# A change to a kernel

A Trainium2 kernel in Tile for eight cores. Each change is traced through the code before it is run; then its result is given, and at the end why.

## The inputs

From the reference program:

~~~python
kernel_name = 'mk_seq_postln_d1_jaxref_r8_b71119'
~~~

The reference program's inputs, by name, type and shape, before any split over the cores:

~~~text
L0_attn_x: bfloat16 [4, 512, 128]
L0_attn_Wq: bfloat16 [128, 128]
L0_attn_Wk: bfloat16 [128, 128]
L0_attn_Wv: bfloat16 [128, 128]
L0_attn_Wg: bfloat16 [128, 128]
L0_attn_Wgk1: bfloat16 [128, 16]
L0_attn_Wgk2: bfloat16 [16, 128]
L0_attn_bgk2: bfloat16 [128]
L0_attn_gamma: bfloat16 [128]
L0_attn_beta: bfloat16 [128]
L0_attn_Wout: bfloat16 [128, 128]
L0_ffn_w1_w: bfloat16 [512, 128]
L0_ffn_w1_s: bfloat16 [512]
L0_ffn_w2_w: bfloat16 [512, 128]
L0_ffn_w2_s: bfloat16 [512]
L0_ffn_h1_w: bfloat16 [512, 512]
L0_ffn_h1_s: bfloat16 [512]
L0_ffn_h2_w: bfloat16 [512, 512]
L0_ffn_h2_s: bfloat16 [512]
L0_ffn_w3_w: bfloat16 [128, 512]
L0_ffn_w3_s: bfloat16 [128]
~~~

## The kernel

This version passes the check below.

~~~python
import ml_dtypes
import numpy as np
import concourse.bass as bass
from concourse import masks, mybir
from concourse.libnrt import CoreAddress, get_dma_mask_from_physical
from concourse.replica_groups import logical_to_physical_core_id
BF = mybir.dt.bfloat16
F32 = mybir.dt.float32
ACTF = mybir.ActivationFunctionType
ALU = mybir.AluOpType
GROUP = [list(range(8))]
def input_shard_spec():
    four = ("core_a", "core_b")
    spec = {"L0_attn_x": (four, None, None)}
    for w in ("w1", "w2"):
        spec["L0_ffn_%s_w" % w] = (four, None)
        spec["L0_ffn_%s_s" % w] = (four,)
    for w in ("h1", "h2"):
        spec["L0_ffn_%s_w" % w] = (four, "hbm")
        spec["L0_ffn_%s_s" % w] = (four,)
    spec["L0_ffn_w3_w"] = (None, four)
    return spec
def _constants():
    p = np.arange(128)
    head = p // 8
    eye = np.eye(128, dtype=np.float32)
    same = (head[:, None] == head[None, :]).astype(np.float32)
    later = (p[:, None] > p[None, :]).astype(np.float32)
    cols = dict(later=later, later_eye=later + eye, same=same, center=eye - 1.0 / 128, half=eye / 2, minus_half=-eye / 2)
    offsets, parts, at = {}, [], 0
    for name, a in cols.items():
        offsets[name] = (at, at + a.shape[1])
        at += a.shape[1]
        parts.append(a)
    table = np.concatenate(parts, axis=1).astype(ml_dtypes.bfloat16)
    masks = np.concatenate([np.zeros_like(same), same], axis=0).astype(ml_dtypes.bfloat16)
    return offsets, table, masks
def kernel(tc, ins, outs):
    nc = tc.nc
    out = outs[0][:]
    I = {k.replace("L0_", ""): v[:] for k, v in ins.items()}
    offsets, table_np, masks_np = _constants()
    first = float(ml_dtypes.bfloat16(0.996 * (128e-5) ** 0.5))
    second = float(ml_dtypes.bfloat16((128e-5 - first ** 2) ** 0.5))
    eps_parts = (first / 128, second / 128)
    table_d = nc.inline_tensor(table_np, name="const_table")
    masks_d = nc.inline_tensor(masks_np, name="const_masks")
    from contextlib import ExitStack
    ENG = mybir.EngineType
    with ExitStack() as ctx:
        sb = ctx.enter_context(tc.sbuf_pool(name="sb", bufs=1))
        ps = ctx.enter_context(tc.psum_pool(name="ps", bufs=1))
        def T(shape, dt=BF, name=None):
            return sb.tile(shape, dt, name=name)
        def bank(n, shape, dt=F32, name=None):
            return ps.tile(shape, dt, name=name, tag="bank%d" % n, bufs=1)
        pe, act, dve, pool, sp_ = nc.tensor, nc.scalar, nc.vector, nc.gpsimd, nc.sync
        WCOLS = 7 * 128
        H1, H2, W1, W2, W3 = 0, 256, 512, 640, 768
        every = T([128, 8, WCOLS], name="every")
        rest = [T([64, 8, 256], BF, name="rest%d" % h) for h in range(2)]
        sched = ctx.enter_context(ExitStack())
        sched.enter_context(tc.manual_schedule(engines={ENG.PE, ENG.DVE, ENG.Activation, ENG.Pool, ENG.SP}))
        pe_half = pe.snap(pe.partition_id() % 2)
        xt = T([128, 2, 2, 128], name="xt")
        tab = T([128, table_np.shape[1]], name="tab")
        mask = T([128, 128], name="mask")
        wgk1 = T([128, 128], name="wgk1")
        wgk2 = T([128, 128], name="wgk2")
        bmat = T([128, 128], name="bmat")
        wk, wq, wv, wg, wo = (T([128, 128], name=n) for n in ("wk", "wq", "wv", "wg", "wo"))
        wsh = T([128, WCOLS], name="wsh")
        srow = T([128, WCOLS], name="srow")
        gbt = T([128, 2], name="gbt")
        s3c = T([128, 1], name="s3c")
        zero = T([128, 512], BF, name="zero")
        dve.memset(wgk2[:], 0.0)
        dve.memset(wgk1[:], 0.0)
        dve.memset(zero[:], 0.0)
        dve.memset(bmat[:], 0.0)
        eye_t = T([128, 128], name="eye_t")
        pool.dma_start(out=wgk2[0:16, :], in_=I["attn_Wgk2"])
        pool.dma_start(out=bmat[0:1, :], in_=I["attn_bgk2"].unsqueeze(0))
        masks.make_identity(nc, eye_t[:])
        eye = eye_t[:]
        def row(src, at, times):
            r = src.unsqueeze(0).unsqueeze(1).to_broadcast((128, times, 128))
            return dict(out=srow[:, at:at + times * 128].rearrange("p (t c) -> p t c", t=times), in_=r)
        act.preload_act_table_set("natural_log_exp_and_others")
        act.dma_start(out=wgk1[:, 0:16], in_=I["attn_Wgk1"])
        sp_.dma_start(out=xt[:], in_=I["attn_x"][0].rearrange("(h p b) j -> p h b j", h=2, p=128, b=2))
        sp_.dma_start(out=wk[:], in_=I["attn_Wk"])
        sp_.dma_start(out=wv[:], in_=I["attn_Wv"])
        pool.dma_start(out=wq[:], in_=I["attn_Wq"])
        sp_.dma_start(out=wsh[:, H1:H1 + 256], in_=I["ffn_h1_w"])
        sp_.dma_start(out=wsh[:, H2:H2 + 256], in_=I["ffn_h2_w"])
        act.dma_start(**row(I["ffn_h1_s"], H1, 2))
        act.dma_start(**row(I["ffn_h2_s"], H2, 2))
        sp_.dma_start(out=wsh[:, W1:W1 + 128], in_=I["ffn_w1_w"])
        sp_.dma_start(out=wsh[:, W2:W2 + 128], in_=I["ffn_w2_w"])
        sp_.dma_start(out=wsh[:, W3:W3 + 128], in_=I["ffn_w3_w"])
        sp_.dma_start(out=s3c[:], in_=I["ffn_w3_s"].unsqueeze(1))
        sp_.dma_start(out=tab[:], in_=table_d[:, :])
        sp_.dma_start(out=wg[:], in_=I["attn_Wg"])
        sp_.dma_start(**row(I["ffn_w1_s"], W1, 1))
        sp_.dma_start(**row(I["ffn_w2_s"], W2, 1))
        sp_.dma_start(out=wo[:], in_=I["attn_Wout"])
        sp_.dma_start(out=gbt[:, 0:1], in_=I["attn_gamma"].unsqueeze(1))
        sp_.dma_start(out=gbt[:, 1:2], in_=I["attn_beta"].unsqueeze(1))
        def const(name):
            a, b = offsets[name]
            return tab[:, a:b]
        nones = T([128, 256], name="nones")
        meanc = T([128, 1], name="meanc")
        eps = T([128, 1], F32, name="eps")
        xo = T([128, 260], name="xo")
        xp_ = T([128, 256], name="xp_")
        gate = T([128, 257], F32, name="gate")
        cum = T([128, 257], F32, name="cum")
        dve.memset(nones[:], -1.0)
        dve.memset(meanc[:], 1.0 / 128)
        dve.memset(eps[:], 1e-5)
        nhalf = T([128, 2], F32, name="nhalf")
        epsc = T([128, 2], name="epsc")
        for n in range(2):
            dve.memset(epsc[:, n:n + 1], eps_parts[n])
        dve.memset(nhalf[:], -0.5)
        dve.memset(xo[:, 256:260], 0.0)
        dve.memset(gate[:, 256:257], 0.0)
        dve.memset(cum[:, 0:1], 1.0)
        for h in range(2):
            dve.memset(rest[h][:, 1:8, :], 0.0)
        warm = bank(7, [128, 512], F32, "warm")
        def heat(n, cols=512):
            for _ in range(n):
                pe.matmul(warm[:, 0:cols], zero[:, 0:128], zero[:, 0:cols], start=True, stop=True)
        heat(1)
        heat(1, 256)
        H = [slice(0, 128), slice(128, 256)]
        xo_ps = bank(4, [128, 256], BF, "xo_ps")
        for b in range(2):
            src = xt[:, bass.ds(pe_half, 1), 1 - b, :].rearrange("p o j -> p (o j)")
            pe.transpose(xo_ps[:, H[b]], src, eye)
        w1T_ps = bank(5, [128, 128], BF, "w1T_ps")
        pe.transpose(w1T_ps[:], wgk1[:], eye)
        xp_ps = bank(6, [128, 256], BF, "xp_ps")
        for b in range(2):
            pe.transpose(xp_ps[:, H[b]], xt[:, 0, 1 - b, :], eye)
        heat(1, 256)
        dve.tensor_copy(xo[:, 0:256], xo_ps[:])
        wgk1T = T([128, 128], name="wgk1T")
        act.mul(wgk1T[:], w1T_ps[:], -1.0)
        act.copy(xp_[:], xp_ps[:])
        own = xo[:, 0:256]
        own_e = xo[:, 128:256]
        own_o = xo[:, 0:128]
        own_shift = xo[:, 0:258].rearrange("p (s c) -> p s c", s=2)[:, :, 0:128]
        prev = [xp_[:, h] for h in H]
        wrepk = T([128, 8, 128], name="wrepk")
        wrepq = T([128, 8, 128], name="wrepq")
        for w, wr in ((wk, wrepk), (wq, wrepq)):
            pool.tensor_copy(
                wr[:].rearrange("i k (h v) -> i k h v", v=8),
                w[:].rearrange("i (h k) -> i k h", k=8).unsqueeze(3).to_broadcast((128, 8, 16, 8)),
            )
        pid = pool.partition_id()
        pool.dma_start(out=mask[:], in_=masks_d[bass.ds((pid % 2) * 128, 128), :])
        w12_ps = bank(5, [128, 128], F32, "w12_ps")
        pe.matmul(w12_ps[:], wgk1T[:], wgk2[:], start=True, stop=True)
        w12 = T([128, 128], name="w12")
        dve.tensor_copy(w12[:], w12_ps[:])
        w12r = T([128, 128], name="w12r")
        dve.tensor_tensor(w12r[:], w12_ps[:], w12[:], ALU.subtract)
        y_ps = bank(3, [128, 256], F32, "y_ps")
        pe.matmul(y_ps[:], bmat[:], nones[:], start=True, stop=False)
        v_ps = bank(4, [128, 256], F32, "v_ps")
        pe.matmul(v_ps[:], wv[:], own, start=True, stop=True)
        pe.matmul(y_ps[:], w12[:], own, start=False, stop=False)
        pe.matmul(y_ps[:], w12r[:], own, start=False, stop=True)
        vv = T([128, 2, 128], name="vv")
        act.copy(vv[:].rearrange("p b t -> p (b t)"), v_ps[:])
        krO, krE = [], []
        def krep(lst, at, cols, name):
            t = bank(at, [128, 4, 128], F32, name)
            g = len(lst)
            for n in range(4):
                pe.matmul(t[:, n, :], wrepk[:, 4 * g + n, :], cols, start=True, stop=True)
            lst.append(t)
        kv_o = T([128, 8, 128], name="kv_o")
        kv_e = T([128, 8, 128], name="kv_e")
        vge = T([128, 128], name="vge")
        def kvmul(dst, src, g, v):
            dve.tensor_tensor(dst[:, 4 * g:4 * g + 4], src[g][:], v.unsqueeze(1).to_broadcast((128, 4, 128)), ALU.mult)
        krep(krO, 0, own_o, "krO")
        yp_ps = bank(5, [128, 2, 128], F32, "yp_ps")
        for b in range(2):
            pe.matmul(yp_ps[:, b, :], nones[:, 0:128], bmat[:], start=True, stop=False)
            pe.matmul(yp_ps[:, b, :], prev[b], w12[:], start=False, stop=False)
            pe.matmul(yp_ps[:, b, :], prev[b], w12r[:], start=False, stop=True)
        ypf = yp_ps[:].rearrange("p b c -> p (b c)")
        krep(krO, 1, own_o, "krO")
        krep(krE, 2, own_e, "krE")
        a_own = T([128, 256], F32, name="a_own")
        e_own = T([128, 256], F32, name="e_own")
        l_own = T([128, 256], F32, name="l_own")
        sp = T([128, 256], F32, name="sp")
        for h in H:
            act.activation(a_own[:, h], y_ps[:, h], ACTF.Abs)
        for h in H:
            act.activation(e_own[:, h], a_own[:, h], ACTF.Exp, scale=-1.0)
        for h in H:
            act.activation(l_own[:, h], e_own[:, h], ACTF.Ln, bias=1.0)
        kvmul(kv_o, krO, 0, vv[:, 0, :])
        for h in H:
            dve.scalar_tensor_tensor(sp[:, h], y_ps[:, h], 0.0, l_own[:, h], ALU.max, ALU.add)
        a_prev = T([128, 256], F32, name="a_prev")
        e_prev = T([128, 256], F32, name="e_prev")
        l_prev = T([128, 256], BF, name="l_prev")
        r_prev = T([128, 256], BF, name="r_prev")
        act.activation(a_prev[:], ypf, ACTF.Abs)
        act.activation(gate[:, H[0]], sp[:, H[0]], ACTF.Exp, scale=-1.0 / 16)
        act.activation(gate[:, H[1]], sp[:, H[1]], ACTF.Exp, scale=-1.0 / 16)
        kvmul(kv_o, krO, 1, vv[:, 0, :])
        dve.tensor_tensor(vge[:], vv[:, 1, :], gate[:, 0:128], ALU.mult)
        pair = T([128, 128], F32, name="pair")
        dve.tensor_tensor(pair[:], gate[:, 0:128], gate[:, 128:256], ALU.mult)
        qr = T([128, 8, 2, 128], name="qr")
        qp = {}
        def qrep(g):
            qp[g] = bank(g % 2, [128, 2, 2, 128], F32, "qp")
            for n in range(2):
                pe.matmul(qp[g][:, n], wrepq[:, 2 * g + n, :], own_shift, start=True, stop=True)
        def qcopy(g):
            act.copy(qr[:, 2 * g:2 * g + 2].rearrange("p k b t -> p (k b t)"), qp[g][:].rearrange("p k b t -> p (k b t)"))
        def qgate(g):
            pool.tensor_tensor(
                qr[:, 2 * g:2 * g + 2, 1, :], qr[:, 2 * g:2 * g + 2, 1, :],
                gate[:, 129:257].unsqueeze(1).to_broadcast((128, 2, 128)), ALU.mult,
            )
        wog = T([128, 128], name="wog")
        wob = T([128, 128], name="wob")
        gbf = T([128, 2], F32, name="gbf")
        wt_ps = bank(4, [128, WCOLS], BF, "wt_ps")
        mine = T([128, WCOLS], name="mine")
        qrep(0)
        krep(krE, 3, own_e, "krE")
        qrep(1)
        u_ps = []
        def ustart(g):
            u_ps.append(bank((6, 2)[g], [128, 4, 128], F32, "u_ps"))
            pe.matmul(u_ps[g][:], eye, kv_o[:, 4 * g:4 * g + 4], start=True, stop=False)
        def uend(g):
            pe.matmul(u_ps[g][:], eye, kv_e[:, 4 * g:4 * g + 4], start=False, stop=True)
        ustart(0)
        for n in range(6):
            pe.transpose(wt_ps[:, n * 128:(n + 1) * 128], wsh[:, n * 128:(n + 1) * 128], eye)
        qcopy(0)
        act.activation(e_prev[:], a_prev[:], ACTF.Exp, scale=-1.0)
        act.activation(r_prev[:], ypf, ACTF.Relu)
        act.activation(l_prev[:], e_prev[:], ACTF.Ln, bias=1.0)
        qcopy(1)
        qgate(0)
        s3f = T([128, 1], F32, name="s3f")
        s3_eye = T([128, 128], name="s3_eye")
        s3_mean = T([128, 128], name="s3_mean")
        pool.tensor_copy(s3f[:], s3c[:])
        pool.tensor_scalar(s3_eye[:], eye, s3f[:], None, ALU.mult)
        pool.tensor_scalar(s3_mean[:], nones[:, 0:128], s3f[:], 1.0 / 128, ALU.mult, ALU.mult)
        pool.tensor_copy(gbf[:], gbt[:])
        qgate(1)
        kvmul(kv_e, krE, 0, vge[:])
        kvmul(kv_e, krE, 1, vge[:])
        kvp_ps = bank(7, [128, 2, 2, 128], F32, "kvp_ps")
        for b in range(2):
            pe.matmul(kvp_ps[:, 0, b, :], prev[b], wk[:], start=True, stop=True)
            pe.matmul(kvp_ps[:, 1, b, :], prev[b], wv[:], start=True, stop=True)
        qrep(2)
        uend(0)
        w3_ps = bank(3, [128, 128], F32, "w3_ps")
        dl_ps = bank(5, [128, 2, 128], F32, "dl_ps")
        for b, first in ((0, "later"), (1, "later_eye")):
            for n, part in enumerate((r_prev, l_prev)):
                pe.matmul(dl_ps[:, b, :], const(first), part[:, 0:128], start=n == 0, stop=False)
                pe.matmul(dl_ps[:, b, :], const("later"), part[:, 128:256], start=False, stop=n == 1)
        ustart(1)
        uend(1)
        pe.matmul(w3_ps[:], wsh[:, W3:W3 + 128], s3_eye[:], start=True, stop=False)
        pe.matmul(w3_ps[:], wsh[:, W3:W3 + 128], s3_mean[:], start=False, stop=True)
        qrep(3)
        decay = T([128, 256], F32, name="decay")
        qcopy(2)
        act.activation(decay[:], dl_ps[:].rearrange("p b c -> p (b c)"), ACTF.Exp, scale=-1.0 / 16)
        kprev = T([128, 2, 128], name="kprev")
        act.copy(kprev[:].rearrange("p b c -> p (b c)"), kvp_ps[:, 0].rearrange("p b c -> p (b c)"))
        act.copy(mine[:, W3:W3 + 128], w3_ps[:])
        qcopy(3)
        qgate(2)
        send = ctx.enter_context(ExitStack())
        cc = send.enter_context(tc.collective(replica_groups=GROUP, shared_outs=[every[:]], sems=1))
        qgate(3)
        S = T([128, 8, 128], name="S")
        prod = T([128, 8, 2, 128], name="prod")
        def scan(k):
            dve.tensor_tensor_scan(S[:, k, :], pair[:], u_ps[k // 4][:, k % 4, :], 0.0, ALU.mult, ALU.add)
        def prods(k, n):
            dve.tensor_tensor(
                prod[:, k:k + n], S[:, k:k + n].unsqueeze(2).to_broadcast((128, n, 2, 128)), qr[:, k:k + n], ALU.mult,
            )
        o_ps = bank(7, [128, 260], F32, "o_ps")
        o_shift = o_ps[:, 0:258].rearrange("p (s c) -> p s c", s=2)[:, :, 0:128]
        def sums(k, n, last=False):
            for kk in range(k, k + n):
                pe.matmul(o_shift, const("center"), prod[:, kk], start=False, stop=last and kk == k + n - 1)
        for k in range(3):
            scan(k)
        vhat = T([128, 2, 128], name="vhat")
        dve.tensor_tensor(vhat[:].rearrange("p b c -> p (b c)"), kvp_ps[:, 1].rearrange("p b c -> p (b c)"), decay[:], ALU.mult)
        scan(3)
        dve.tensor_tensor(mine[:, 0:W3], wt_ps[:, 0:W3], srow[:, 0:W3], ALU.mult)
        g_ps = bank(5, [128, 256], F32, "g_ps")
        pe.matmul(g_ps[:], wg[:], own, start=True, stop=True)
        a_g = T([128, 256], BF, name="a_g")
        g_sb = T([128, 256], BF, name="g_sb")
        e_g = T([128, 256], F32, name="e_g")
        l_g = T([128, 256], BF, name="l_g")
        sig = T([128, 256], F32, name="sig")
        sg = T([128, 256], BF, name="sg")
        st_ps = bank(0, [128, 128], F32, "st_ps")
        for b in range(2):
            pe.matmul(st_ps[:], kprev[:, b, :], vhat[:, b, :], start=b == 0, stop=b == 1)
        q_ps = bank(1, [128, 3, 128], F32, "q_ps")
        pe.matmul(q_ps[:, 0:2, :], wq[:], own, start=True, stop=True)
        pe.matmul(q_ps[:, 2, :], wk[:], own_e, start=True, stop=True)
        woT_ps = bank(4, [128, 128], BF, "woT_ps")
        pe.transpose(woT_ps[:], wo[:], eye)
        qq = T([128, 3, 128], name="qq")
        woT = T([128, 128], name="woT")
        rr = T([128, 256], name="rr")
        a0 = T([128, 128], name="a0")
        act.copy(g_sb[:], g_ps[:])
        act.copy(qq[:], q_ps[:])
        act.activation(a_g[:], g_sb[:], ACTF.Abs)
        act.copy(woT[:], woT_ps[:])
        act.activation(e_g[:], a_g[:], ACTF.Exp, scale=-1.0)
        st_bd = T([128, 128], BF, name="st_bd")
        dve.tensor_tensor(st_bd[:], st_ps[:], mask[:], ALU.mult)
        prods(0, 4)
        dve.tensor_tensor_scan(cum[:, 1:129], pair[:], zero[:, 0:128], 1.0, ALU.mult, ALU.add)
        scan(4)
        scan(5)
        scan(6)
        prods(4, 2)
        scan(7)
        prods(6, 1)
        prods(7, 1)
        pe.matmul(o_ps[:], eye, zero[:, 0:260], start=True, stop=False)
        r_ps = bank(3, [128, 256], F32, "r_ps")
        pe.matmul(r_ps[:], st_bd[:], qq[:, 0:2, :].rearrange("p b t -> p (b t)"), start=True, stop=True)
        qk = T([128, 128], name="qk")
        pool.tensor_tensor(qk[:], qq[:, 2, :], qq[:, 1, :], ALU.mult)
        (recv,) = cc.sems
        inc = cc.remote_dma_broadcast_einops(every[:], mine[:], remote_sem=recv, repeat="R p f -> S p R f")
        cc.wait_inc(recv, inc, acquire=[every[:]])
        send.close()
        pool.tensor_tensor(cum[:, 129:257], gate[:, 128:256], cum[:, 0:128], ALU.mult)
        sums(0, 4)
        a0_ps = bank(0, [128, 128], F32, "a0_ps")
        pe.matmul(a0_ps[:], const("same"), qk[:], start=True, stop=True)
        woc_ps = bank(4, [128, 128], F32, "woc_ps")
        pe.matmul(woc_ps[:], woT[:], const("center"), start=True, stop=True)
        act.copy(rr[:], r_ps[:])
        act.activation(l_g[:], e_g[:], ACTF.Ln, bias=1.0)
        act.copy(a0[:], a0_ps[:])
        act.activation(wob[:], woc_ps[:], ACTF.Copy, scale=gbf[:, 1:2])
        sg_ps = bank(5, [128, 256], F32, "sg_ps")
        pe.matmul(sg_ps[:], const("half"), a_g[:], start=True, stop=False)
        pe.matmul(sg_ps[:], const("minus_half"), g_sb[:], start=False, stop=False)
        pe.matmul(sg_ps[:], eye, l_g[:], start=False, stop=True)
        act.activation(sig[:], sg_ps[:], ACTF.Exp, scale=-1.0)
        act.activation(wog[:], woc_ps[:], ACTF.Copy, scale=gbf[:, 0:1])
        cr = T([128, 256], name="cr")
        dv = T([128, 128], name="dv")
        pool.tensor_tensor(cr[:], rr[:], cum[:, 1:257], ALU.mult)
        pool.tensor_tensor(dv[:], a0[:], vv[:, 1, :], ALU.mult)
        pool.tensor_tensor(sg[:], g_sb[:], sig[:], ALU.mult)
        sums(4, 2)
        xc_ps = bank(6, [128, 2, 128], F32, "xc_ps")
        pe.matmul(o_ps[:, 0:256], const("center"), cr[:], start=False, stop=False)
        sums(6, 1)
        pe.matmul(o_ps[:, 128:256], const("center"), dv[:], start=False, stop=False)
        sums(7, 1, True)
        junk = bank(2, [128, 512], F32, "junk")
        def keep_warm(n, cols=512):
            for _ in range(n):
                pe.matmul(junk[:, 0:cols], zero[:, 0:128], zero[:, 0:cols], start=True, stop=True)
        xres = T([128, 2, 128], F32, name="xres")
        for b in range(2):
            pe.matmul(xc_ps[:, b, :], xo[:, H[b]], const("center"), start=True, stop=False)
            pe.matmul(xc_ps[:, b, :], sg[:, H[b]], wob[:], start=False, stop=True)
        sq = T([128, 256], BF, name="sq")
        act.activation(sq[:], o_ps[:, 0:256], ACTF.Square)
        m = T([128, 256], BF, name="m")
        dve.tensor_tensor(m[:], o_ps[:, 0:256], sg[:], ALU.mult)
        dve.tensor_copy(xres[:].rearrange("p b j -> p (b j)"), xc_ps[:].rearrange("p b j -> p (b j)"))
        var_ps = bank(0, [128, 2], F32, "var_ps")
        a_ps = bank(1, [128, 2, 128], F32, "a_ps")
        for b in range(2):
            pe.matmul(var_ps[:, b:b + 1], sq[:, H[b]], meanc[:], start=True, stop=True)
        for b in range(2):
            pe.matmul(a_ps[:, b, :], m[:, H[b]], wog[:], start=True, stop=True)
        lnv = T([128, 2], F32, name="lnv")
        rstd = T([128, 2], F32, name="rstd")
        act.activation(lnv[:], var_ps[:], ACTF.Ln, bias=eps[:])
        act.activation(rstd[:], lnv[:], ACTF.Exp, scale=-0.5)
        xp = T([128, 2, 128], BF, name="xp")
        xsq = T([128, 2, 128], F32, name="xsq")
        ss1 = T([128, 2], F32, name="ss1")
        ln1 = T([128, 2], F32, name="ln1")
        rs1 = T([128, 2], F32, name="rs1")
        for b in range(2):
            dve.scalar_tensor_tensor(xp[:, b, :], a_ps[:, b, :], rstd[:, b:b + 1], xres[:, b, :], ALU.mult, ALU.add)
        for b in range(2):
            act.activation(xsq[:, b, :], xp[:, b, :], ACTF.Square, scale=128.0 ** -0.5, accum_out=ss1[:, b:b + 1])
        act.activation(ln1[:], ss1[:], ACTF.Ln, bias=eps[:])
        act.activation(rs1[:], ln1[:], ACTF.Exp, scale=-0.5)
        act.preload_act_table_set("silu_and_others")
        x1 = T([128, 2, 128], BF, name="x1")
        x1T_ps = [bank(n, [128, 128], BF, "x1T_ps") for n in (5, 7)]
        x1T = T([128, 256], BF, name="x1T")
        keep_warm(6)
        for b in range(2):
            dve.tensor_scalar(x1[:, b, :], xp[:, b, :], rs1[:, b:b + 1], None, ALU.mult)
            pe.transpose(x1T_ps[b][:], x1[:, b, :], eye)
        for b in range(2):
            dve.tensor_copy(
                x1T[:].rearrange("j (h b p) -> j h b p", h=2, b=2)[:, :, 1 - b, :], x1T_ps[b][:].rearrange("j (h p) -> j h p", h=2),
            )
        def wslot(rank, at):
            return every[:, rank, at:at + 128]
        hid = [[T([128, 4, 128], name="hid%d%d" % (n, b)) for b in range(2)] for n in range(3)]
        th = T([128, 2, 4, 128], name="th")
        at1 = [[(0, 2), (3, 4)], [(5, 7), (1, 6)]]
        for b in range(2):
            for q in range(2):
                p1 = bank(at1[b][q][0], [128, 2, 128], F32, "p1")
                p2 = bank(at1[b][q][1], [128, 2, 128], F32, "p2")
                for w, p, at in ((0, p1, W1), (1, p2, W2)):
                    for n in range(2):
                        pe.matmul(p[:, n, :], wslot(2 * (2 * q + n) + w, at), x1T[:, H[b]], start=True, stop=True)
                act.activation(th[:, b, 2 * q:2 * q + 2, :], p1[:], ACTF.Silu)
                dve.tensor_tensor(hid[0][b][:, 2 * q:2 * q + 2, :], th[:, b, 2 * q:2 * q + 2, :], p2[:], ALU.mult)
        act.preload_act_table_set("gelu_and_others")
        at2 = {(1, 0): (0, 3), (1, 1): (5, 1), (2, 0): (2, 4), (2, 1): (7, 6)}
        def layer(n, b, at):
            for q in range(2):
                acc = bank(at2[n, b][q], [128, 2, 128], F32, "acc%d%d" % (n, b))
                for o in range(2):
                    ob = 2 * q + o
                    for ib in range(4):
                        pe.matmul(acc[:, o, :], wslot(2 * ob + ib // 2, at + 128 * (ib % 2)), hid[n - 1][b][:, ib, :], start=ib == 0, stop=ib == 3)
                act.activation(hid[n][b][:, 2 * q:2 * q + 2, :], acc[:], ACTF.Gelu)
        layer(1, 0, H1)
        layer(1, 1, H1)
        layer(2, 0, H2)
        layer(2, 1, H2)
        cc = send.enter_context(tc.collective(replica_groups=GROUP, shared_outs=[r[:] for r in rest], sems=2))
        ysq = T([128, 130], F32, name="ysq")
        ss2 = T([128, 2], F32, name="ss2")
        rs2 = T([128, 2], F32, name="rs2")
        fin = [T([128, 128], BF, name="fin%d" % h) for h in range(2)]
        y3 = [bank(n, [128, 130], F32, "y3") for n in (0, 5)]
        for b in range(2):
            pe.matmul(y3[b][:, 128:130], nones[:, 0:128], epsc[:], start=True, stop=True)
            pe.matmul(y3[b][:, 0:128], x1T[:, H[b]], eye, start=True, stop=False)
            for ib in range(4):
                pe.matmul(y3[b][:, 0:128], hid[2][b][:, ib, :], wslot(2 * ib, W3), start=False, stop=ib == 3)
            act.activation(ysq[:], y3[b][:], ACTF.Square, scale=128.0 ** -0.5, accum_out=ss2[:, b:b + 1])
            pool.tensor_tensor(rs2[:, b:b + 1], ss2[:, b:b + 1], nhalf[:, 0:1], ALU.pow)
            dve.tensor_scalar(fin[b][:], y3[b][:, 0:128], rs2[:, b:b + 1], None, ALU.mult)
        rows = out.rearrange("a (h p b) j -> p (a h) (b j)", h=2, p=128, b=2)
        for arm in tc.SwitchCoreId(engines=[mybir.EngineType.Pool], n=128):
            rank = arm.logical % 8
            base = arm.logical - rank
            phys = [logical_to_physical_core_id(base + r, 0) for r in range(8)]
            dst = CoreAddress.from_physical(phys[0])
            mask_of = [get_dma_mask_from_physical(c, phys[0]) for c in phys]
            if rank:
                for h in range(2):
                    for b in range(2):
                        cc.remote_dma(
                            rest[h][:, rank, b * 128:b * 128 + 128], fin[h][64 * b:64 * b + 64, :], remote_sem=cc.sems[h],
                            pid=dst.pnc, routing_id=dst.rid, dma_engine_mask=mask_of[rank],
                        )
            else:
                total = 2 * sum(bin(mk).count("1") for mk in mask_of[1:])
                cc.wait_entry_barrier(synchronizes=[r[:] for r in rest])
                for h in range(2):
                    cc.wait_inc(cc.sems[h], total, acquire=[rest[h][:]])
        send.close()
        for h in range(2):
            nc.sync.dma_start(out=rows[64 * h:64 * h + 64, 0, :].rearrange("p (b j) -> b p j", b=2), in_=fin[h][:])
        for h in range(2):
            nc.sync.dma_start(out=rows[64 * h:64 * h + 64, 1:8, :], in_=rest[h][:, 1:8, :])
        sched.close()
~~~

## The check

Each version is built for the chip and then run in the instruction-level simulator with its race detector on. The run must end, and the outputs must be finite and agree with the reference within bounds. A version can fail by a data race, a semaphore race, a deadlock, NaN or inf, wrong values, a read of memory that it has not written, or a refusal by the build. The simulator fills memory that was never written with NaN and refuses most reads of bytes that still belong to an earlier tile. Tile gives a tile its slot at its first write; tiles of one tag take their slots in the order in which the code first writes them, while other ready work may be reordered; a deadlock over slots is found when the kernel is built.

## Change 1, to the kernel above

~~~diff
--- before.py
+++ after.py
@@ -96,10 +96,10 @@
         sp_.dma_start(out=wsh[:, H2:H2 + 256], in_=I["ffn_h2_w"])
         act.dma_start(**row(I["ffn_h1_s"], H1, 2))
         act.dma_start(**row(I["ffn_h2_s"], H2, 2))
+        sp_.dma_start(out=s3c[:], in_=I["ffn_w3_s"].unsqueeze(1))
         sp_.dma_start(out=wsh[:, W1:W1 + 128], in_=I["ffn_w1_w"])
         sp_.dma_start(out=wsh[:, W2:W2 + 128], in_=I["ffn_w2_w"])
         sp_.dma_start(out=wsh[:, W3:W3 + 128], in_=I["ffn_w3_w"])
-        sp_.dma_start(out=s3c[:], in_=I["ffn_w3_s"].unsqueeze(1))
         sp_.dma_start(out=tab[:], in_=table_d[:, :])
         sp_.dma_start(out=wg[:], in_=I["attn_Wg"])
         sp_.dma_start(**row(I["ffn_w1_s"], W1, 1))
@@ -221,9 +221,14 @@
         act.activation(gate[:, H[0]], sp[:, H[0]], ACTF.Exp, scale=-1.0 / 16)
         act.activation(gate[:, H[1]], sp[:, H[1]], ACTF.Exp, scale=-1.0 / 16)
         kvmul(kv_o, krO, 1, vv[:, 0, :])
-        dve.tensor_tensor(vge[:], vv[:, 1, :], gate[:, 0:128], ALU.mult)
         pair = T([128, 128], F32, name="pair")
-        dve.tensor_tensor(pair[:], gate[:, 0:128], gate[:, 128:256], ALU.mult)
+        s3f = T([128, 1], F32, name="s3f")
+        s3_eye = T([128, 128], name="s3_eye")
+        s3_mean = T([128, 128], name="s3_mean")
+        pool.tensor_copy(s3f[:], s3c[:])
+        pool.tensor_scalar(s3_eye[:], eye, s3f[:], None, ALU.mult)
+        pool.tensor_tensor(vge[:], vv[:, 1, :], gate[:, 0:128], ALU.mult)
+        pool.tensor_tensor(pair[:], gate[:, 0:128], gate[:, 128:256], ALU.mult)
         qr = T([128, 8, 2, 128], name="qr")
         qp = {}
         def qrep(g):
@@ -260,11 +265,6 @@
         act.activation(l_prev[:], e_prev[:], ACTF.Ln, bias=1.0)
         qcopy(1)
         qgate(0)
-        s3f = T([128, 1], F32, name="s3f")
-        s3_eye = T([128, 128], name="s3_eye")
-        s3_mean = T([128, 128], name="s3_mean")
-        pool.tensor_copy(s3f[:], s3c[:])
-        pool.tensor_scalar(s3_eye[:], eye, s3f[:], None, ALU.mult)
         pool.tensor_scalar(s3_mean[:], nones[:, 0:128], s3f[:], 1.0 / 128, ALU.mult, ALU.mult)
         pool.tensor_copy(gbf[:], gbt[:])
         qgate(1)
@@ -274,30 +274,35 @@
         for b in range(2):
             pe.matmul(kvp_ps[:, 0, b, :], prev[b], wk[:], start=True, stop=True)
             pe.matmul(kvp_ps[:, 1, b, :], prev[b], wv[:], start=True, stop=True)
-        qrep(2)
         uend(0)
-        w3_ps = bank(3, [128, 128], F32, "w3_ps")
         dl_ps = bank(5, [128, 2, 128], F32, "dl_ps")
         for b, first in ((0, "later"), (1, "later_eye")):
             for n, part in enumerate((r_prev, l_prev)):
                 pe.matmul(dl_ps[:, b, :], const(first), part[:, 0:128], start=n == 0, stop=False)
                 pe.matmul(dl_ps[:, b, :], const("later"), part[:, 128:256], start=False, stop=n == 1)
+        qrep(2)
         ustart(1)
         uend(1)
+        q_ps = bank(3, [128, 3, 128], F32, "q_ps")
+        pe.matmul(q_ps[:, 0:2, :], wq[:], own, start=True, stop=True)
+        pe.matmul(q_ps[:, 2, :], wk[:], own_e, start=True, stop=True)
+        w3_ps = bank(5, [128, 128], F32, "w3_ps")
         pe.matmul(w3_ps[:], wsh[:, W3:W3 + 128], s3_eye[:], start=True, stop=False)
         pe.matmul(w3_ps[:], wsh[:, W3:W3 + 128], s3_mean[:], start=False, stop=True)
         qrep(3)
-        decay = T([128, 256], F32, name="decay")
+        kvsb = T([128, 2, 2, 128], name="kvsb")
+        act.copy(kvsb[:], kvp_ps[:])
+        decay = T([128, 2, 128], F32, name="decay")
+        act.activation(decay[:], dl_ps[:], ACTF.Exp, scale=-1.0 / 16)
         qcopy(2)
-        act.activation(decay[:], dl_ps[:].rearrange("p b c -> p (b c)"), ACTF.Exp, scale=-1.0 / 16)
-        kprev = T([128, 2, 128], name="kprev")
-        act.copy(kprev[:].rearrange("p b c -> p (b c)"), kvp_ps[:, 0].rearrange("p b c -> p (b c)"))
+        qq = T([128, 3, 128], name="qq")
+        act.copy(qq[:], q_ps[:])
         act.copy(mine[:, W3:W3 + 128], w3_ps[:])
-        qcopy(3)
+        vhat = T([128, 2, 128], name="vhat")
+        pool.tensor_tensor(vhat[:], kvsb[:, 1], decay[:], ALU.mult)
         qgate(2)
-        send = ctx.enter_context(ExitStack())
-        cc = send.enter_context(tc.collective(replica_groups=GROUP, shared_outs=[every[:]], sems=1))
-        qgate(3)
+        qk = T([128, 128], name="qk")
+        pool.tensor_tensor(qk[:], qq[:, 2, :], qq[:, 1, :], ALU.mult)
         S = T([128, 8, 128], name="S")
         prod = T([128, 8, 2, 128], name="prod")
         def scan(k):
@@ -311,13 +316,9 @@
         def sums(k, n, last=False):
             for kk in range(k, k + n):
                 pe.matmul(o_shift, const("center"), prod[:, kk], start=False, stop=last and kk == k + n - 1)
-        for k in range(3):
+        for k in range(4):
             scan(k)
-        vhat = T([128, 2, 128], name="vhat")
-        dve.tensor_tensor(vhat[:].rearrange("p b c -> p (b c)"), kvp_ps[:, 1].rearrange("p b c -> p (b c)"), decay[:], ALU.mult)
-        scan(3)
-        dve.tensor_tensor(mine[:, 0:W3], wt_ps[:, 0:W3], srow[:, 0:W3], ALU.mult)
-        g_ps = bank(5, [128, 256], F32, "g_ps")
+        g_ps = bank(6, [128, 256], F32, "g_ps")
         pe.matmul(g_ps[:], wg[:], own, start=True, stop=True)
         a_g = T([128, 256], BF, name="a_g")
         g_sb = T([128, 256], BF, name="g_sb")
@@ -325,70 +326,68 @@
         l_g = T([128, 256], BF, name="l_g")
         sig = T([128, 256], F32, name="sig")
         sg = T([128, 256], BF, name="sg")
-        st_ps = bank(0, [128, 128], F32, "st_ps")
-        for b in range(2):
-            pe.matmul(st_ps[:], kprev[:, b, :], vhat[:, b, :], start=b == 0, stop=b == 1)
-        q_ps = bank(1, [128, 3, 128], F32, "q_ps")
-        pe.matmul(q_ps[:, 0:2, :], wq[:], own, start=True, stop=True)
-        pe.matmul(q_ps[:, 2, :], wk[:], own_e, start=True, stop=True)
-        woT_ps = bank(4, [128, 128], BF, "woT_ps")
-        pe.transpose(woT_ps[:], wo[:], eye)
-        qq = T([128, 3, 128], name="qq")
         woT = T([128, 128], name="woT")
         rr = T([128, 256], name="rr")
         a0 = T([128, 128], name="a0")
         act.copy(g_sb[:], g_ps[:])
-        act.copy(qq[:], q_ps[:])
+        qcopy(3)
         act.activation(a_g[:], g_sb[:], ACTF.Abs)
-        act.copy(woT[:], woT_ps[:])
-        act.activation(e_g[:], a_g[:], ACTF.Exp, scale=-1.0)
+        dve.tensor_tensor_scan(cum[:, 1:129], pair[:], zero[:, 0:128], 1.0, ALU.mult, ALU.add)
+        send = ctx.enter_context(ExitStack())
+        cc = send.enter_context(tc.collective(replica_groups=GROUP, shared_outs=[every[:]], sems=1))
+        pool.tensor_tensor(cum[:, 129:257], gate[:, 128:256], cum[:, 0:128], ALU.mult)
+        qgate(3)
+        prods(0, 4)
+        dve.tensor_tensor(mine[:, 0:W3], wt_ps[:, 0:W3], srow[:, 0:W3], ALU.mult)
         st_bd = T([128, 128], BF, name="st_bd")
+        st_ps = bank(4, [128, 128], F32, "st_ps")
+        woT_ps = bank(0, [128, 128], BF, "woT_ps")
+        pe.transpose(woT_ps[:], wo[:], eye)
+        pe.matmul(o_ps[:], eye, zero[:, 0:260], start=True, stop=False)
+        sums(0, 4)
+        for b in range(2):
+            pe.matmul(st_ps[:], kvsb[:, 0, b, :], vhat[:, b, :], start=b == 0, stop=b == 1)
+        scan(4)
         dve.tensor_tensor(st_bd[:], st_ps[:], mask[:], ALU.mult)
-        prods(0, 4)
-        dve.tensor_tensor_scan(cum[:, 1:129], pair[:], zero[:, 0:128], 1.0, ALU.mult, ALU.add)
-        scan(4)
         scan(5)
         scan(6)
         prods(4, 2)
         scan(7)
         prods(6, 1)
         prods(7, 1)
-        pe.matmul(o_ps[:], eye, zero[:, 0:260], start=True, stop=False)
-        r_ps = bank(3, [128, 256], F32, "r_ps")
+        a0_ps = bank(3, [128, 128], F32, "a0_ps")
+        pe.matmul(a0_ps[:], const("same"), qk[:], start=True, stop=True)
+        r_ps = bank(1, [128, 256], F32, "r_ps")
         pe.matmul(r_ps[:], st_bd[:], qq[:, 0:2, :].rearrange("p b t -> p (b t)"), start=True, stop=True)
-        qk = T([128, 128], name="qk")
-        pool.tensor_tensor(qk[:], qq[:, 2, :], qq[:, 1, :], ALU.mult)
         (recv,) = cc.sems
         inc = cc.remote_dma_broadcast_einops(every[:], mine[:], remote_sem=recv, repeat="R p f -> S p R f")
         cc.wait_inc(recv, inc, acquire=[every[:]])
         send.close()
-        pool.tensor_tensor(cum[:, 129:257], gate[:, 128:256], cum[:, 0:128], ALU.mult)
-        sums(0, 4)
-        a0_ps = bank(0, [128, 128], F32, "a0_ps")
-        pe.matmul(a0_ps[:], const("same"), qk[:], start=True, stop=True)
-        woc_ps = bank(4, [128, 128], F32, "woc_ps")
+        act.copy(woT[:], woT_ps[:])
+        act.activation(e_g[:], a_g[:], ACTF.Exp, scale=-1.0)
+        act.copy(a0[:], a0_ps[:])
+        act.activation(l_g[:], e_g[:], ACTF.Ln, bias=1.0)
+        act.copy(rr[:], r_ps[:])
+        woc_ps = bank(0, [128, 128], F32, "woc_ps")
         pe.matmul(woc_ps[:], woT[:], const("center"), start=True, stop=True)
-        act.copy(rr[:], r_ps[:])
-        act.activation(l_g[:], e_g[:], ACTF.Ln, bias=1.0)
-        act.copy(a0[:], a0_ps[:])
-        act.activation(wob[:], woc_ps[:], ACTF.Copy, scale=gbf[:, 1:2])
         sg_ps = bank(5, [128, 256], F32, "sg_ps")
         pe.matmul(sg_ps[:], const("half"), a_g[:], start=True, stop=False)
         pe.matmul(sg_ps[:], const("minus_half"), g_sb[:], start=False, stop=False)
         pe.matmul(sg_ps[:], eye, l_g[:], start=False, stop=True)
         act.activation(sig[:], sg_ps[:], ACTF.Exp, scale=-1.0)
+        act.activation(wob[:], woc_ps[:], ACTF.Copy, scale=gbf[:, 1:2])
         act.activation(wog[:], woc_ps[:], ACTF.Copy, scale=gbf[:, 0:1])
         cr = T([128, 256], name="cr")
         dv = T([128, 128], name="dv")
+        pool.tensor_tensor(dv[:], a0[:], vv[:, 1, :], ALU.mult)
         pool.tensor_tensor(cr[:], rr[:], cum[:, 1:257], ALU.mult)
-        pool.tensor_tensor(dv[:], a0[:], vv[:, 1, :], ALU.mult)
         pool.tensor_tensor(sg[:], g_sb[:], sig[:], ALU.mult)
         sums(4, 2)
+        pe.matmul(o_ps[:, 128:256], const("center"), dv[:], start=False, stop=False)
+        sums(6, 1)
+        pe.matmul(o_ps[:, 0:256], const("center"), cr[:], start=False, stop=False)
+        sums(7, 1, True)
         xc_ps = bank(6, [128, 2, 128], F32, "xc_ps")
-        pe.matmul(o_ps[:, 0:256], const("center"), cr[:], start=False, stop=False)
-        sums(6, 1)
-        pe.matmul(o_ps[:, 128:256], const("center"), dv[:], start=False, stop=False)
-        sums(7, 1, True)
         junk = bank(2, [128, 512], F32, "junk")
         def keep_warm(n, cols=512):
             for _ in range(n):
@@ -402,7 +401,7 @@
         m = T([128, 256], BF, name="m")
         dve.tensor_tensor(m[:], o_ps[:, 0:256], sg[:], ALU.mult)
         dve.tensor_copy(xres[:].rearrange("p b j -> p (b j)"), xc_ps[:].rearrange("p b j -> p (b j)"))
-        var_ps = bank(0, [128, 2], F32, "var_ps")
+        var_ps = bank(3, [128, 2], F32, "var_ps")
         a_ps = bank(1, [128, 2, 128], F32, "a_ps")
         for b in range(2):
             pe.matmul(var_ps[:, b:b + 1], sq[:, H[b]], meanc[:], start=True, stop=True)
~~~

### Trace

1. The hunks in order.
   - The `s3c` load moves ahead of the `W1` load on the SP queue.
   - `vge` and `pair` move from DVE to Pool, behind `s3f` and `s3_eye`, which are hoisted; `s3_mean` stays after `qgate(0)`.
   - `qrep(2)` goes after the `dl_ps` matmuls. `q_ps` moves from bank 1 to bank 3, and `w3_ps` from bank 3 to bank 5.
   - `kvsb` [128,2,2,128] replaces `kprev`. `decay` becomes 3-D, and `vhat` and an early `qk` run on Pool.
   - Four scans run in a row, and `g_ps` moves from bank 5 to 6.
   - `st_ps` moves from bank 0 to 4, `woT_ps` from 4 to 0, `a0_ps` from 0 to 3, `r_ps` from 3 to 1, `woc_ps` from 4 to 0 and `var_ps` from 0 to 3.
   - The first collective opens later. `cum`, the zeroing of `o_ps`, `sums(0, 4)` and the ScalarE order are rearranged, and the `dv` matmul goes before the `cr` matmul.

2. Do the Pool operands stay off PSUM? The Trainium skill (PSUM page) says that GpSimd cannot touch PSUM. `vge` reads `vv` and `gate`, and `pair` reads `gate` twice. `vhat` reads `kvsb[:, 1]` and `decay`, and `qk` reads `qq`. All of these are `sb` tiles. The former `vhat` read `kvp_ps`, but that read is now `act.copy(kvsb[:], kvp_ps[:])` on ScalarE. The shapes are [128,128] throughout, or [128,2,128] against [128,2,128]. Legal.

3. Are all names bound and written before their first read? `s3f` is copied from `s3c`, whose load was issued far above. `s3_eye` uses `eye`, made by Pool. `s3_mean` needs `nones` (a DVE memset) and `s3f`. `kprev` has no use left: the state matmul reads `kvsb[:, 0, b, :]`. The four quarters of `kvp_ps` are written by two trips of `b`, so `kvsb` holds no unwritten bytes. `decay` covers both `b` of `dl_ps`. `qq` is written before `qk`. `cum` columns 1:129 come from the DVE scan, 129:257 from Pool, and column 0 from the memset; the Pool multiply reads 0:128 after the scan in the code. Closed.

4. Bank chains, as tile order with the last reader of each:
   - bank 0: qp0 (`qcopy(0)`), qp2 (`qcopy(2)`), `woT_ps` (`woT`), `woc_ps` (`wob`, `wog`), later `p1`.
   - bank 1: qp1, qp3 (`qcopy(3)`), `r_ps` (`rr`), `a_ps`.
   - bank 2: krE group 0, `u_ps[1]` (scans 4–7), `junk`.
   - bank 3: `y_ps`, krE group 1, `q_ps` (`qq`), `a0_ps` (`a0`), `var_ps`.
   - bank 4: `v_ps`, `wt_ps` (the `mine` multiply), `st_ps` (`st_bd`).
   - bank 5: `yp_ps`, `dl_ps` (`decay`), `w3_ps` (copy to `mine`), `sg_ps`.
   - bank 6: `xp_ps`, `u_ps[0]` (scans 0–3), `g_ps` (`g_sb`), `xc_ps`.
   - bank 7: `warm`, `kvp_ps` (`kvsb` alone), `o_ps`.
   
   Each new tile's first write follows the old tile's last reader in code order, apart from cross-engine pairs, taken next.

5. Can the per-engine orders form a cycle? First, PE up to `qrep(3)`. `uend(0)` needs `kv_e` group 0, hence `vge` from Pool. Pool's `vge` needs `gate`, which needs `sp` from DVE, placed before the `kv_e` multiplies. The chain is forward. `dl_ps` needs `yp_ps` free: `a_prev` and `r_prev` are ScalarE entries before `qcopy(1)`. `q_ps` needs the second `kv_e` multiply, which `uend(1)` needs too. `w3_ps` needs `decay`; ScalarE reaches that after `qcopy(1)` and `kvsb`, both fed by earlier PE work. `qrep(3)` needs `qcopy(1)`. No cycle so far.

6. The middle part. `g_ps` waits for `scan(3)`. DVE does scans 0–3 after both `kv_e` multiplies, with `pair` from Pool, which precedes `qgate(0)`. ScalarE does `kvsb`, `decay`, `qcopy(2)`, `qq`, the `mine` copy, `g_sb`, `qcopy(3)`. Each source is an earlier PE entry than the next one's. Could `vhat`, `qgate(2)` and `qk` block Pool? They need `decay`, `qcopy(2)` and `qq`, none of which needs a later Pool entry. `qgate(3)` needs `qcopy(3)`, which hangs on `g_ps` and `scan(3)`, not on later Pool work.

7. `sums(0, 4)` now stands in PE before `st_ps`. It needs `prods(0, 4)`, which reads `qr` 0–3: `qgate(0)` and `qgate(1)`, both early. `st_ps` needs bank 4, so the `mine` multiply; DVE has that right after `prods(0, 4)` and before `scan(4)` and `st_bd`. `st_bd` then waits for `st_ps`, a PE entry waiting on nothing later in DVE. `r_ps` waits for `st_bd` and `qcopy(3)`. Closed forward.

8. The tail on ScalarE: `woT`, `e_g`, `a0`, `l_g`, `rr`, `sig`, `wob`, `wog`. PE has `a0_ps` and `r_ps` before `woc_ps`, so `a0` and `rr` have producers that do not wait for `woc_ps`. `woc_ps` needs `woT`, earlier. `sg_ps` needs `l_g`, `a_g` and `g_sb`, all before `sig`. `wob` still reads a live `woc_ps`; its next bank-0 tile is far below. Pool's `dv`, `cr` and `sg` need `a0`, `rr` and `sig`. No reverse edge.

9. Do the accumulation flags still hold? In bank 7 `pe.matmul(o_ps[:], eye, zero[:, 0:260], start=True...)` now precedes `sums(0, 4)`, so the bits of all 260 columns are set and each `start=False` adds. No other start falls in bank 7 before `sums(7, 1, True)`. In bank 5 the `b` groups of `dl_ps` finish one after the other; the second start clears bits, not data, as the Trainium skill's PSUM page says. `q_ps` has two closed groups in turn. `u_ps[0]` stays open in bank 6, where nothing else starts before `uend(0)`.

10. Values: `vhat` now takes `v` rounded to bf16 before the product. The result was bf16 already, so this adds about one more rounding. `dv` before `cr` only reorders fp32 sums. `kvsb[:, 0]` equals the old `kprev`.

11. Collective: does anything that the broadcast needs sit behind `cc.wait_inc`? `mine` columns 768–895 come from ScalarE, the rest from DVE, both before it and fed by Pool entries before it. The readers of `every` are far below. The open is later on all eight cores alike, so no core skews the pairing. The lowering of the collective is not printed; the bracketed sequence itself is unchanged. SBUF grows by 512 bytes a partition.

12. No fault is found. The riskiest new access is the first write of `st_ps` in bank 4 against the read of `wt_ps`; it closes because `dve.tensor_tensor(mine[:, 0:W3], wt_ps[:, 0:W3], ...)` stands on DVE before `st_bd`. The forecast is a pass.

Verdict before the run: it passes the check (chance of passing: 88 in 100).

### Result

The version passed the check.

## Why change 1 passed

A near version read memory that it had not written, or went out of bounds:

~~~text
concourse.bass_interp.WorkerFailure: Worker process crashed during simulation: 1 (exit code 1), 2 (exit code 1), 3 (exit code 1), 4 (exit code 1), 5 (exit code 1), 6 (exit code 1), 7 (exit code 1), 8 (exit code 1)
Worker 1 raised RuntimeError: Attempt to read data for sbuf tensor cum_161 (id: 32) accessed memory that's partially uninitialized
(The other workers' errors are in this exception's `raised`, and on stderr.)
~~~

From that version to this one:

~~~diff
--- before.py
+++ after.py
@@ -304,8 +304,4 @@
         qk = T([128, 128], name="qk")
         pool.tensor_tensor(qk[:], qq[:, 2, :], qq[:, 1, :], ALU.mult)
-        send = ctx.enter_context(ExitStack())
-        cc = send.enter_context(tc.collective(replica_groups=GROUP, shared_outs=[every[:]], sems=1))
-        pool.tensor_tensor(cum[:, 129:257], gate[:, 128:256], cum[:, 0:128], ALU.mult)
-        qgate(3)
         S = T([128, 8, 128], name="S")
         prod = T([128, 8, 2, 128], name="prod")
@@ -338,4 +334,8 @@
         act.activation(a_g[:], g_sb[:], ACTF.Abs)
         dve.tensor_tensor_scan(cum[:, 1:129], pair[:], zero[:, 0:128], 1.0, ALU.mult, ALU.add)
+        send = ctx.enter_context(ExitStack())
+        cc = send.enter_context(tc.collective(replica_groups=GROUP, shared_outs=[every[:]], sems=1))
+        pool.tensor_tensor(cum[:, 129:257], gate[:, 128:256], cum[:, 0:128], ALU.mult)
+        qgate(3)
         prods(0, 4)
         dve.tensor_tensor(mine[:, 0:W3], wt_ps[:, 0:W3], srow[:, 0:W3], ALU.mult)
~~~

The place most easily broken is the Pool product that fills the second half of `cum`. `pool.tensor_tensor(cum[:, 129:257], gate[:, 128:256], cum[:, 0:128], ALU.mult)` reads columns 0 to 127. Column 0 comes from `dve.memset(cum[:, 0:1], 1.0)`; columns 1 to 127 come only from `dve.tensor_tensor_scan(cum[:, 1:129], pair[:], zero[:, 0:128], 1.0, ALU.mult, ALU.add)`.

The rule, from the code: Tile orders a read after writes already traced, so the scan must stand above the product in the text. In this version it does, directly before `send` is opened.

In the near version the product, with `send`, `cc` and `qgate(3)`, stood after the `qk` product, above the scan. At that point only column 0 was written, so the read found unwritten bytes: the message names `cum_161` as "partially uninitialized". The first hunk of the near diff removes those four lines there; the second puts them back below the scan, and the run passes.

In the near version `qgate(3)` also stood above `qcopy(3)`, which fills the bytes of `qr` it multiplies. The message names only `cum`; whether `qr` would have been reported next was not run. The same move cures both.

On a chip. No chip run of this version is shown, and a pass in the simulator leaves that open.

The trace in hindsight. The forecast was right. Step 3 decided it: it names all three writers of `cum` and states that the Pool multiply reads 0:128 "after the scan in the code". Step 6 ties `qgate(3)` to `qcopy(3)`, the other order the near version broke.

One sentence of step 6 is false: "Each source is an earlier PE entry than the next one's" fails for the last pair, since `qrep(3)`, the source of `qcopy(3)`, stands on PE before the `g_ps` matmul, the source of `g_sb`. It does no harm: `g_ps` waits for `scan(3)`, which needs nothing from `qcopy(3)`, so the order makes `qcopy(3)` wait longer but closes no cycle. 

Step 12 ranked `st_ps` against `wt_ps` in bank 4 as the riskiest access; the near run shows the more fragile order was that of `cum`, which step 3 had closed in one sentence. Step 11 left the collective's lowering open; the pass settles it for the simulator.

To carry over. When a Pool instruction that reads a tile is moved together with neighbouring lines, check that every column it reads already has a writer above it in the text, the part filled by another engine included.
